# A change to a kernel

A Trainium2 kernel in raw Bass. Each change is traced through the code before it is run; then its result is given, and at the end why.

## The inputs

The reference program's inputs, by name, type and shape:

~~~text
x: float32 [6250, 256]
src: int32 [100000]
dst: int32 [100000]
edge_attr_16: float32 [100000, 16]
edge_attr_4: float32 [100000, 4]
L0_gnn_W_n: float32 [256, 256]
L0_gnn_attn_l: float32 [8, 32, 4]
L0_gnn_attn_r: float32 [8, 32, 4]
L0_gnn_attn_m: float32 [8, 16, 4]
L1_gnn_pW0: float32 [256, 256]
L1_gnn_pb0: float32 [256]
L1_gnn_lW0: float32 [256, 256]
L1_gnn_lb0: float32 [256]
L1_gnn_rW0: float32 [256, 256]
L1_gnn_pW1: float32 [256, 256]
L1_gnn_pb1: float32 [256]
L1_gnn_lW1: float32 [256, 256]
L1_gnn_lb1: float32 [256]
L1_gnn_rW1: float32 [256, 256]
L1_gnn_pW2: float32 [256, 256]
L1_gnn_pb2: float32 [256]
L1_gnn_lW2: float32 [256, 256]
L1_gnn_lb2: float32 [256]
L1_gnn_rW2: float32 [256, 256]
L1_gnn_ln_w: float32 [256]
L1_gnn_ln_b: float32 [256]
~~~

## The kernel

This version passes the check below. Parts that the changes do not touch are left out, as marked.

~~~python
import numpy as np
import concourse.bass as bass
from concourse import mybir
from contextlib import ExitStack
from itertools import count
fp32 = mybir.dt.float32
int32 = mybir.dt.int32
ALU = mybir.AluOpType
ACT = mybir.ActivationFunctionType
AX = mybir.AxisListType
P = 128
N, E, D = 6250, 100000, 256
HEADS, HD, KINDS, FEATS = 8, 32, 4, 16
LAYERS = 3
BLOCKS = -(-N // P)
TILES = 7
# ... lines 17 to 28 stand in the diff
DELAY = 2
STARTS = [SUPER * q // GROUP for q in range(GROUP)]
GROUPS = BLOCKS // GROUP
assert BLOCKS == GROUP * GROUPS and CHUNKS == SUPER * SUPERS and SUPERS == GROUPS
HW = HD + 1
WIDE = HEADS * HW
DENSE = 1536
HALF = 512
PASSES = DENSE // HALF
DENSE_BLOCKS = DENSE // P
PASS_BLOCKS = HALF // P
PITCH = N * P // E
WIDTH = 6
MARGIN = (P - WIDTH * PITCH) // 2
LAST_TILE = -(-E // P)
FIRST_TILE = (DENSE - MARGIN) // PITCH
WORK = -(-(LAST_TILE - FIRST_TILE) // WIDTH)
OWN = FIRST_TILE + -(-(DENSE - PITCH * FIRST_TILE + MARGIN) // (WIDTH * PITCH)) * WIDTH
TURNED = 3 * P
PLACES = CHUNKS * TILES
PLACE_OFF = -FIRST_TILE % WIDTH
PLACE_GROUPS = -(-(PLACES + PLACE_OFF) // WIDTH)
assert PITCH * E == N * P and PITCH * FIRST_TILE + MARGIN <= DENSE
RUN = 48
# ... lines 53 to 57 left out
LINE = CHUNKS * TILES
REAL = E - (P - 1) * LINE
REACH = P + 2 * RUN
SPAN = OWN + 2 * RUN
# ... lines 62 to 69 stand in the diff
LN_EPS = 1e-5
NORM_EPS = 1e-12
SLOPE = 0.2
ROOT_SEED = float(0x5f3759df)
# ... lines 74 to 79 left out
        self.sem, self.buffers = sem, buffers
    def done(self, n):
        return self.buffers + n + 1
    def free(self, n):
        return n + 1
def phase(nc, name, **sems):
    stack = ExitStack()
    made = Mem()
    made.of = {}
    name = f"{name}{next(PHASE_NUMBERS)}"
    for key, buffers in sems.items():
        sem = nc.alloc_semaphore(f"{name}_{key}")
        made.of[key] = sem if buffers is None else Count(sem, buffers)
        if buffers:
            nc.gpsimd.sem_inc(sem, buffers)
    handles = [c.sem if isinstance(c, Count) else c for c in made.of.values()]
    def clear():
        nc.clear_and_free_semaphores(handles)
        nc.all_engine_barrier()
    stack.callback(clear)
    nc.all_engine_barrier()
    return stack, stack.enter_context(nc.Block()), made.of
# ... lines 102 to 106 left out
def setup(nc, m, a):
    stack, block, s = phase(nc, "setup", zeroed=0, iota=0, loaded=None, tr_w=0, wt_done=0, fold=0, done_v=0, dv=0, conv=0,
# ... lines 109 to 111 left out
    with stack:
# ... lines 113 to 124 left out
        def _(sp):
# ... lines 126 to 141 left out
            sp.dma_start(m.right_dram[BLOCKS * P:TABLE], m.zeros).then_inc(s["zstored"], 16)
            sp.wait_ge(s["flag_far"].sem, 1)
            sp.dma_start(m.flag_dram[RUN:RUN + CHUNKS * CHUNK].rearrange("(p n) -> p n", p=P), m.lin_f).then_inc(s["fstored"], 16)
# ... lines 145 to 154 left out
            sp.dma_start(m.keys_dram[RUN + P * P:RUN + P * OWN].rearrange("(t e) -> t e", e=P),
                         m.key_rest[0:OWN - P]).then_inc(s["key_put"], 16)
            sp.dma_start(m.keys_dram[0:RUN].rearrange("(o e) -> o e", o=1), m.no_key[0:1]).then_inc(s["key_put"], 16)
            sp.dma_start(m.keys_dram[RUN + P * OWN:].rearrange("(o e) -> o e", o=1), m.no_key[0:1]).then_inc(s["key_put"], 16)
# ... lines 159 to 181 left out
        loads = 16 * (1 + TILES + 5 * LAYERS + 2 + 10 + 2 * HEADS)
        @block.vector
        def _(dve):
# ... lines 185 to 189 left out
            nc.vector.memset(m.zeros, 0.0).then_inc(s["zrows"].sem, 1)
# ... lines 191 to 194 left out
            nc.vector.tensor_scalar(m.ident[:], m.step[:], 0.0, None, ALU.is_equal).then_inc(s["dv"].sem, 1)
            dve.wait_ge(s["loaded"], loads)
# ... lines 197 to 233 left out
            nc.vector.tensor_copy(m.w_node[:, :, D:D + 2 * HEADS * KINDS],
                                  m.ps[:, 2:4, 0:2 * HEADS * KINDS]).then_inc(s["done_v"].sem, 1)
# ... lines 236 to 243 left out
        def _(pe):
            pe.wait_ge(s["odd"].sem, 3)
            nc.tensor.matmul(m.ps[0:1, 4, 0:1], m.odd[:], m.ones[:], start=True, stop=True).then_inc(s["odd_sum"].sem, 1)
            pe.wait_ge(s["loaded"], loads)
# ... lines 248 to 285 left out
def node_features(nc, m, a):
    stack, block, s = phase(nc, "nodes", x0=None, x1=None, ln_stats=0, ln_mv=0, ln_sqrt=0, ln_rstd=0, ln_shift=0, h=2, trans=2, ht=1,
                            mm=GROUP, evac=4, stored=None, out_free=1, zero=0)
    x_g, table, right = group_rows(a["x"]), group_rows(m.table0), group_rows(m.right_dram[0:BLOCKS * P])
    with stack:
# ... lines 291 to 297 left out
        def _(pool):
            with pool.Fori(0, GROUPS) as g:
                pool.wait_ge(s["evac"].sem, s["evac"].done((g + 1) * GROUP - 1))
                group_dma(pool, table, g, m.table_rows, store=True).then_inc(s["stored"], 16)
                group_dma(pool, right, g, m.right_rows, store=True).then_inc(s["stored"], 16)
# ... lines 303 to 333 left out
        def _(act):
            def norm(g, b, turn):
                act.wait_ge(s["ln_mv"].sem, s["ln_mv"].done(g))
                nc.scalar.activation(m.std[:, b, :], m.mv[:, b, :, 1], ACT.Sqrt, bias=m.eps_ln[:, 0:1]).then_inc(s["ln_sqrt"].sem, 1)
                act.wait_ge(s["ln_shift"].sem, s["ln_shift"].done(g))
                act.wait_ge(s["trans"].sem, s["trans"].free(g))
                for j in range(GROUP):
                    last = nc.scalar.activation(m.h[:, b, j, :], m.x_in[:, b, j, :], ACT.Relu,
                                                bias=m.shift[:, b, j:j + 1], scale=m.rstd[:, b, j:j + 1])
# ... lines 343 to 364 left out
        at = c * TILES + t
# ... lines 366 to 372 left out
def count_piece(nc, dve, m, s, piece):
# ... lines 374 to 377 left out
    counted, before = s["counted"].sem, 5 * r - 2 if r else 0
    if kind == 0:
# ... lines 380 to 383 left out
        nc.vector.tensor_tensor(m.same.rearrange("p (s i) -> p s i", s=RUN_PART),
                                m.keys[:, None, 0:SWEEP].to_broadcast([P, RUN_PART, SWEEP]),
                                moved(m.keys[:], RUN_PART * r + 1, [[1, RUN_PART], [1, SWEEP]]), ALU.is_equal).then_inc(counted, 1)
# ... lines 387 to 396 left out
def place_cells(nc, dve, m, s):
# ... lines 398 to 400 left out
    nc.vector.scalar_tensor_tensor(m.later, m.later, NOWHERE, m.keys[:, RUN:RUN + OWN], ALU.mult, ALU.add).then_inc(counted, 1)
# ... lines 402 to 424 left out
        last = nc.tensor.transpose(m.ps[:, bank, k * P:(k + 1) * P], rows[:, k * P:(k + 1) * P], m.ident[:])
# ... lines 426 to 430 left out
def project_relu(nc, act, m, s, n):
    act.wait_ge(s["evac"].sem, s["evac"].done(n))
    nc.scalar.activation(m.b_msg[:], m.b_msg[:], ACT.Relu).then_inc(s["relu"].sem, 1)
# ... lines 434 to 441 left out
        last = nc.tensor.matmul(m.ps[:, 5, :], m.b_hT[:, k * P:(k + 1) * P], m.w_pr[:, l, k, :], start=(k == 0), stop=(k == 1))
    last.then_inc(s["proj"].sem, 1)
def project_bias(nc, dve, m, s, l, n):
# ... lines 445 to 447 left out
    nc.vector.tensor_tensor(of_block(m.root, n), m.ps[:, 5, D:2 * D], m.bias[:, l, D:2 * D], ALU.add).then_inc(s["evac"].sem, 1)
# ... lines 449 to 463 left out
def norm_sqrt(nc, act, m, s, n):
    act.wait_ge(s["mv"].sem, s["mv"].done(n))
    nc.scalar.activation(m.b_std[:], m.b_mv[:, 1:2], ACT.Sqrt, bias=m.eps_ln[:, 0:1]).then_inc(s["std"].sem, 1)
def norm_apply(nc, act, m, s, rows, func, n):
    act.wait_ge(s["shift"].sem, s["shift"].done(n))
    act.wait_ge(s["h_free"].sem, s["h_free"].free(n))
    nc.scalar.activation(m.b_h[:], rows, func, bias=m.b_shift[:, 0:1], scale=m.b_rstd[:, 0:1]).then_inc(s["h"].sem, 1)
# ... lines 471 to 473 left out
def inverse_sqrt(nc, dve, m, s, n):
    newton, at = s["newton"].sem, newton_steps(n)
    y, half, cube = m.b_inv_norm[:], m.b_half[:], m.b_cube[:]
    nc.vector.tensor_scalar(half, m.b_norm2[:], -0.5, None, ALU.mult)
    nc.vector.tensor_scalar(y.bitcast(int32), m.b_norm2[:].bitcast(int32), 1, None, ALU.logical_shift_right).then_inc(newton, 1)
    dve.wait_ge(newton, at[0])
    nc.vector.tensor_scalar(y.bitcast(int32), y.bitcast(int32), -1.0, ROOT_SEED, ALU.mult, ALU.add).then_inc(newton, 1)
# ... lines 481 to 484 left out
        last = nc.vector.scalar_tensor_tensor(y, cube, 1.5, y, ALU.add, ALU.mult)
        last.then_inc(newton if i + 2 < NEWTON else s["inv_norm"].sem, 1)
class AttentionNodes:
# ... lines 488 to 518 left out
    def vector(nc, dve, m, s):
# ... lines 520 to 522 left out
        def second(n):
# ... lines 524 to 537 left out
            nc.vector.tensor_tensor(m.b_o[:].rearrange("p (h c) -> p h c", c=HD), heads[:, :, 0:HD],
                                    m.b_weight[:, :, None].to_broadcast([P, HEADS, HD]), ALU.mult).then_inc(s["norm"].sem, 1)
# ... lines 540 to 557 left out
class LayerNodes:
# ... lines 559 to 589 left out
                pe.wait_ge(s["at"].sem, s["at"].free(n))
# ... lines 591 to 593 left out
                pe.wait_ge(s["at"].sem, s["at"].done(n))
# ... lines 595 to 631 left out
    def scalar(self, nc, act, m, s):
# ... lines 633 to 640 left out
                nc.scalar.activation(m.b_aT[:], m.ps[:, 0, 0:D], ACT.Copy).then_inc(s["at"].sem, 1)
        def second(n):
            if there(n):
                act.wait_ge(s["o"].sem, s["o"].done(n))
                nc.scalar.activation(m.b_ey[:], m.b_o[:], ACT.Square, accum_out=m.b_norm2[:, 0:1]).then_inc(s["norm2"].sem, 1)
                if not self.final:
                    act.wait_ge(s["inv_norm"].sem, s["inv_norm"].done(n))
                    act.wait_ge(s["htrans"].sem, s["htrans"].free(n))
                    nc.scalar.activation(m.b_h[:], m.b_o[:], ACT.Silu, scale=m.b_inv_norm[:, 0:1]).then_inc(s["h"].sem, 1)
# ... lines 650 to 653 left out
def nodes_alone(nc, m, a, name, nodes):
    stack, block, s = phase(nc, name, **nodes.sems)
# ... lines 656 to 681 left out
    for part in range(PASSES):
# ... lines 683 to 713 left out
def chunk_tiles(q):
    at = FIRST_TILE + q * WIDTH
    return range(at, min(at + WIDTH, LAST_TILE))
def landed(u):
    return 16 * sum(len(chunk_tiles(v % WORK)) for v in range(u % RING, u + 1, RING))
def window_base(q):
    return PITCH * FIRST_TILE - MARGIN + q * WIDTH * PITCH
def ring_pieces(at, cols):
    pieces = []
    while cols > 0:
        some = min(cols, TURNED - at % TURNED)
        pieces.append((at % TURNED, some))
# ... lines 726 to 732 stand in the diff
                            lmm=1, o=1, norm2=0, floor=0, newton=0, inv_norm=0, h=1,
                            htrans=1, ht=1, proj=1, evac=1, relu=0, put0=None, put1=None,
                            stats=0, mv=0, square=0, length=0, shift=0, kept0=None, kept1=None, biased=0, scaled=0, out=1,
# ... lines 736 to 745 left out
    with stack:
        @block.gpsimd
        def _(pool):
            for w in sweeps:
                table_done(pool, w.l)
                for q in range(WORK):
                    u = w.chunk0 + q
                    k = u % RING
                    if u >= RING:
                        pool.wait_ge(s["summed"].sem, s["summed"].done(u - RING))
                    for j, t in enumerate(chunk_tiles(q)):
                        pool.indirect_dma_start(m.wide_ring[:, k, j, :], None, m.tables[w.l],
                                                bass.IndirectOffsetOnAxis(ap=m.src[:, t:t + 1], axis=0)).then_inc(s[f"rows{k}"], 16)
        @block.sync
        def _(sp):
            def stream(w, d):
# ... lines 762 to 764 left out
                sp.dma_start(m.a_rows[:, k, :], m.adj[j * P:(j + 1) * P, half * HALF:(half + 1) * HALF]).then_inc(s[f"stream{k}"], 16)
# ... lines 766 to 804 left out
        def _(pe):
            def sweep_step(w, d):
                u = w.step0 + d
                k, j = u % STREAM, d % BLOCKS
                pe.wait_ge(s[f"stream{k}"], 32 * (u // STREAM + 1))
                if j == 0:
                    pe.wait_ge(s["turned"].sem, s["turned"].free(w.pass0 + d // BLOCKS))
# ... lines 812 to 832 left out
            def combine(w, i, q=None):
# ... lines 834 to 836 left out
                if w.dense(i):
                    pe.wait_ge(s["turned"].sem, s["turned"].done(w.pass0 + n // PASS_BLOCKS))
# ... lines 839 to 861 left out
            for w in sweeps:
# ... lines 863 to 866 left out
                def chunk(q):
# ... lines 868 to 879 left out
                    pe.wait_ge(s[f"rows{u % RING}"], landed(u))
# ... lines 881 to 898 left out
        def _(dve):
            def compare(w, q):
                u, tiles = w.chunk0 + q, chunk_tiles(q)
                dve.wait_ge(s["summed"].sem, s["summed"].free(u))
                nc.vector.tensor_tensor(m.wide_hot[:, u % 2, 0:len(tiles), :], m.iota_ps[:, None, :].to_broadcast([P, len(tiles), P]),
                                        m.dst_at[:, tiles[0]:tiles[-1] + 1][:, :, None].to_broadcast([P, len(tiles), P]),
                                        ALU.is_equal).then_inc(s["onehot"].sem, 1)
# ... lines 906 to 988 left out
        def _(act):
            def keep(w, q):
                u = w.chunk0 + q
                act.wait_ge(s["summed"].sem, s["summed"].done(u))
                act.wait_ge(s["flipped"].sem, s["flipped"].free(u))
                nc.scalar.activation(m.kept_sums[:, u % 2, :], m.ps[:, 6 + u % 2, 0:D], ACT.Copy).then_inc(s["kept"].sem, 1)
            def first(w, i):
# ... lines 996 to 1002 left out
                if w.there(i - 2):
                    u = w.slot0 + i - 2
                    act.wait_ge(s["evac"].sem, s["evac"].done(u))
                    nc.scalar.activation(m.l_msg[:, u % 2, :], m.l_msg[:, u % 2, :], ACT.Relu).then_inc(s["relu"].sem, 1)
            def second(w, i):
# ... lines 1008 to 1010 left out
                if not w.final:
# ... lines 1012 to 1015 left out
                    nc.scalar.activation(m.b_h[:], m.b_o[:], ACT.Silu, scale=m.b_inv_norm[:, 0:1]).then_inc(s["h"].sem, 1)
# ... lines 1017 to 1023 left out
                nc.scalar.activation(m.l_msg[:, i % 2, :], m.b_o[:], ACT.Identity, bias=m.b_shift[:, 0:1],
                                     scale=m.b_inv_norm[:, 0:1]).then_inc(s["h"].sem, 1)
            def turn(w, part):
# ... lines 1027 to 1032 left out
                last.then_inc(s["turned"].sem, 1)
            for w in sweeps:
                turns = 0
                def chunk(q):
# ... lines 1037 to 1040 left out
                    keep(w, q)
                    if i is not None:
                        second(w, i)
                    if turns < PASSES and steps_done(q) >= (turns + 1) * BLOCKS:
                        turn(w, turns)
# ... lines 1046 to 1054 stand in the diff
                            keys=None, zeros=0, zeroed=None, counted=0, built=None)
# ... lines 1056 to 1062 stand in the diff
        slot_at[SUPER * g + STARTS[q] + 2] = n
    slot_at[CHUNKS], slot_at[CHUNKS + 1] = BLOCKS - 2, BLOCKS - 1
    assert len(slot_at) == BLOCKS and max(slot_at) == CHUNKS + 1
    steps = CHUNKS + 6
    def at_step(c, later):
        n = slot_at.get(c - later)
        return [] if n is None else [n]
# ... lines 1070 to 1072 left out
    def edges_in(eng, c):
        eng.wait_ge(s[f"edges{c % EDGES}"], 16 * loads * (c // EDGES + 1))
    def rows_in(eng, c):
        eng.wait_ge(s[f"rows{c % RING}"], 16 * TILES * (c // RING + 1))
    def score_at(c):
        return HEADS + c % SLOTS * TILES * HEADS
    with stack:
        @block.gpsimd
        def _(pool):
            placed = 0
            for c in range(CHUNKS):
# ... lines 1084 to 1094 stand in the diff
            pool.wait_ge(s["built"], 16 * OWN)
        @block.sync
        def _(sp):
# ... lines 1098 to 1115 stand in the diff
                    stored(sp, c)
                sp.wait_ge(s["kept"].sem, s["kept"].done(c))
                sp.dma_start(m.sums[bass.ds(at, P)], m.sums_out[:, c % 2, :]).then_inc(s[f"store{c % 2}"], 16)
            def sums_in(n):
# ... lines 1120 to 1125 left out
                sp.wait_ge(s["x1"].sem, s["x1"].done(n))
                sp.dma_start(block_rows(m.x1, n), m.b_o[:]).then_inc(s["x1_put"], 16)
            def message_out(n):
                sp.wait_ge(s["relu"].sem, s["relu"].done(n))
# ... lines 1130 to 1135 stand in the diff
                for n in range(BLOCKS):
# ... lines 1137 to 1143 stand in the diff
                        sp.wait_ge(s["zeros"].sem, 1)
                    sp.dma_start(block_rows(m.adj, c - ZERO_FROM).rearrange("p (k n) -> p k n", n=ZEROS),
                                 m.zero_rows[:, None, :].to_broadcast([P, DENSE // ZEROS, ZEROS])).then_inc(s["zeroed"], 16)
                if 0 < c <= CHUNKS:
                    window_out(c - 1)
                for n in at_step(c, 0):
                    x1_out(n)
                for n in at_step(c, 4):
# ... lines 1152 to 1158 left out
        def _(pe):
            def kinds_of(c):
                k = c % EDGES
                edges_in(pe, c)
                if c:
                    pe.wait_ge(s["masked"].sem, s["masked"].done(c - 1))
                nc.tensor.matmul(m.ps[:, 0, 0:TILES * 32], m.e_featT[:, k, :], m.attn_edge[:].rearrange("f t c -> f (t c)"),
                                 start=True, stop=False)
                pe.wait_ge(s["oht"].sem, s["oht"].done(c))
                for t in range(TILES):
                    last = nc.tensor.matmul(m.ps[:, 0, t * 32:(t + 1) * 32], m.one_hotT[:, t * P:(t + 1) * P],
                                            m.right[:, k, :], start=False, stop=False)
                last.then_inc(s["right"].sem, 1)
            def left_of(c):
                rows_in(pe, c)
                nc.tensor.matmul(m.ps[:, 0, 0:TILES * 32].rearrange("p (t n) -> p t n", t=TILES), m.ident[:],
                                 m.ring[:, c % RING, :, WIDE:ROW], start=False, stop=True).then_inc(s["kinds"].sem, 1)
# ... lines 1176 to 1181 stand in the diff
                nc.tensor.matmul(m.ps[0:cols, 1, RUN:RUN + P], m.score[:, at:at + cols], m.ident[:], start=True, stop=True)
                nc.tensor.matmul(m.ps[0:cols, 1, RUN + P:REACH], m.score[:, at + HEADS:at + HEADS + cols], m.ident[:, 0:RUN],
                                 start=True, stop=True).then_inc(s["xt"].sem, 1)
            def to_edges(c):
                cols = TILES * HEADS
                pe.wait_ge(s["bwd"].sem, s["bwd"].done(c))
                nc.tensor.transpose(m.ps[:, 1, 512 - cols:512], m.seg_max, m.ident[0:cols, 0:cols]).then_inc(s["mt"].sem, 1)
            def sum_tiles(c, tiles):
                parity, k = c % 2, c % RING
                if tiles[0] == 0:
                    pe.wait_ge(s["denoms"].sem, s["denoms"].done(c))
                    pe.wait_ge(s["weighed"].sem, s["weighed"].done(c))
                    pe.wait_ge(s["onehot"].sem, s["onehot"].done(c))
                    pe.wait_ge(s["kept"].sem, s["kept"].free(c))
                for t in tiles:
                    last = nc.tensor.matmul(m.ps[:, 6 + parity, 0:SUMC], m.one_hot[:, parity, t, :], m.ring[:, k, t, 0:SUMC],
                                            start=(t == 0), stop=(c == 0 and t == TILES - 1))
                if tiles[-1] < TILES - 1:
                    return
                if c:
                    pe.wait_ge(s["kept"].sem, s["kept"].done(c - 1))
                    pe.wait_ge(s["shifted"].sem, s["shifted"].done(c - 1))
                    last = nc.tensor.matmul(m.ps[:, 6 + parity, 0:SUMC], m.shift_mat[:, parity, :], m.sums_out[:, 1 - parity, :],
                                            start=False, stop=True)
                last.then_inc(s["summed"].sem, 1)
# ... lines 1207 to 1211 left out
            def project(n):
                pe.wait_ge(s["ht"].sem, s["ht"].done(n))
                if n:
                    pe.wait_ge(s["evac"].sem, s["evac"].done(n - 1))
                for k in range(2):
# ... lines 1217 to 1250 stand in the diff
                kinds4 = m.ps[:, 0, 0:TILES * 32].rearrange("p (t h n) -> p t h n", t=TILES, n=KINDS)
                prod4 = m.kinds.rearrange("p (t h n) -> p t h n", t=TILES, n=KINDS)
                mask4 = m.e_mask[:, k, :].rearrange("p (t n) -> p t n", n=KINDS)[:, :, None, :].to_broadcast([P, TILES, HEADS, KINDS])
                edges_in(dve, c)
                dve.wait_ge(s["kinds"].sem, s["kinds"].done(c))
                nc.vector.tensor_tensor(prod4, kinds4, mask4, ALU.mult).then_inc(s["masked"].sem, 1)
                dve.wait_ge(s["masked"].sem, s["masked"].done(c))
                nc.vector.tensor_reduce(m.score0, m.kinds.rearrange("p (f n) -> p f n", n=KINDS), AX.X, ALU.add).then_inc(s["red"].sem, 1)
                dve.wait_ge(s["red"].sem, s["red"].done(c))
                last = nc.vector.scalar_tensor_tensor(m.score[:, at:at + cols], m.score0, SLOPE, m.score0, ALU.mult, ALU.max)
                if c % SLOTS == 0:
                    tile = m.score0[:, 0:HEADS]
                    last = nc.vector.scalar_tensor_tensor(m.score[:, HEADS + SLOTS * cols:], tile, SLOPE, tile, ALU.mult, ALU.max)
                if c % SLOTS == SLOTS - 1:
                    tile = m.score0[:, cols - HEADS:]
                    last = nc.vector.scalar_tensor_tensor(m.score[:, 0:HEADS], tile, SLOPE, tile, ALU.mult, ALU.max)
                last.then_inc(s["leaky"].sem, 1)
                nc.vector.memset(m.ring[:, c % RING, :, WIDE:SUMC], 1.0)
            def run_maxima(c):
                k, cols = c % EDGES, TILES * HEADS
                edges_in(dve, c)
                dve.wait_ge(s["xt"].sem, s["xt"].done(c))
                forward = m.ps[0:cols, 1, REACH:2 * REACH]
                nc.vector.tensor_tensor_scan(forward, m.flags[:, k, 0:REACH], m.ps[0:cols, 1, 0:REACH],
                                             -FAR, ALU.add, ALU.max).then_inc(s["fwd"].sem, 1)
                dve.wait_ge(s["fwd"].sem, s["fwd"].done(c))
                nc.vector.tensor_tensor_scan(m.run_max[:, RUN:][:, ::-1], m.flags[:, k, RUN + 1:REACH + 1][:, ::-1],
                                             forward[:, RUN:][:, ::-1], -FAR, ALU.add, ALU.max).then_inc(s["bwd"].sem, 1)
            def below_max(c):
                at, cols = score_at(c), TILES * HEADS
                dve.wait_ge(s["mt"].sem, s["mt"].done(c))
                if c:
                    dve.wait_ge(s["denoms"].sem, s["denoms"].done(c - 1))
                nc.vector.tensor_tensor(m.diff, m.score[:, at:at + cols], m.ps[:, 1, 512 - cols:512],
                                        ALU.subtract).then_inc(s["diff"].sem, 1)
            def shifting(c):
                if c >= 2:
                    dve.wait_ge(s["summed"].sem, s["summed"].done(c - 2))
                nc.vector.tensor_scalar(m.shift_mat[:, c % 2, :], m.step_att, m.shift_by[:, c:c + 1], None,
                                        ALU.is_equal).then_inc(s["shifted"].sem, 1)
            def weigh(c):
                k = c % RING
                dve.wait_ge(s["expd"].sem, s["expd"].done(c))
                weights = m.weights[:, c % 2].rearrange("p (t h) -> p t h", h=HEADS)
                nc.vector.tensor_tensor(ring_heads[k][:, :, :, 0:HD], ring_heads[k][:, :, :, 0:HD],
                                        weights[:, :, :, None].to_broadcast([P, TILES, HEADS, HD]),
                                        ALU.mult).then_inc(s["weighed"].sem, 1)
            def node(n):
# ... lines 1299 to 1309 left out
                nc.vector.tensor_tensor(m.b_o[:].rearrange("p (h c) -> p h c", c=HD), heads[:, :, 0:HD],
                                        m.b_weight[:, :, None].to_broadcast([P, HEADS, HD]), ALU.mult).then_inc(s["norm"].sem, 1)
# ... lines 1312 to 1323 left out
            def biased(n):
                dve.wait_ge(s["proj"].sem, s["proj"].done(n))
                if n:
                    dve.wait_ge(s["put"], 16 * n)
# ... lines 1328 to 1347 stand in the diff
                        count_piece(nc, dve, m, s, piece)
                    elif piece == 3 * RUN_PARTS:
                        place_cells(nc, dve, m, s)
                for n in at_step(c, 1):
                    node_norm(n)
                for n in at_step(c, 0):
                    node(n)
                for n in at_step(c, 4):
# ... lines 1356 to 1366 stand in the diff
                act.wait_ge(s["diff"].sem, s["diff"].done(c))
                if c >= 2:
                    act.wait_ge(s["weighed"].sem, s["weighed"].done(c - 2))
# ... lines 1370 to 1375 stand in the diff
                for t in range(TILES):
                    at = c * TILES + t
                    last = nc.scalar.activation(m.one_hot[:, c % 2, t, :], m.iota_row[:], ACT.Abs,
                                                bias=m.dst_rel[:, at:at + 1], scale=-1.0)
                last.then_inc(s["apart"].sem, 1)
                act.wait_ge(s["apart"].sem, s["apart"].done(c))
                nc.scalar.activation(m.one_hot[:, c % 2], m.one_hot[:, c % 2], ACT.Relu, bias=1.0, scale=-1.0).then_inc(s["onehot"].sem, 1)
            def keep(c):
                act.wait_ge(s["summed"].sem, s["summed"].done(c))
                if c >= 2:
                    act.wait_ge(s[f"store{c % 2}"], 16 * (c // 2))
                nc.scalar.activation(m.sums_out[:, c % 2, :], m.ps[:, 6 + c % 2, 0:SUMC], ACT.Copy).then_inc(s["kept"].sem, 1)
            def normed(n):
# ... lines 1389 to 1391 left out
                nc.scalar.activation(m.b_h[:], m.b_o[:], ACT.Relu, bias=m.b_shift[:, 0:1],
                                     scale=m.b_inv_norm[:, 0:1]).then_inc(s["h"].sem, 1)
            def turned(n):
                act.wait_ge(s["htrans"].sem, s["htrans"].done(n))
                if n:
                    act.wait_ge(s["proj"].sem, s["proj"].done(n - 1))
                nc.scalar.activation(m.b_hT[:], m.ps[:, 4, 0:D], ACT.Copy).then_inc(s["ht"].sem, 1)
# ... lines 1399 to 1416 stand in the diff
    weigh = attend == "sum"
    tiles = CHUNKS * TILES
    with stack:
        @block.sync
        def _(sp):
            with sp.Fori(0, tiles) as t:
                sp.wait_ge(s["edges_free"].sem, s["edges_free"].free(t))
                sp.dma_start(m.g_dst_bc, m.dst_tiles[bass.ds(t, 1)].to_broadcast([P, P])).then_inc(s["edges"], 16)
# ... lines 1425 to 1427 left out
        def _(pool):
            with pool.Fori(0, tiles) as t:
# ... lines 1430 to 1432 left out
                if attend == "max":
                    pool.indirect_dma_start(m.g_right, None, m.right_dram,
                                            bass.IndirectOffsetOnAxis(ap=m.g_dst, axis=0)).then_inc(s["got"], 16)
                if attend == "sum":
                    pool.indirect_dma_start(m.g_max, None, m.max_dram,
                                            bass.IndirectOffsetOnAxis(ap=m.g_dst, axis=0)).then_inc(s["got"], 16)
                width = HEADS if attend == "max" else SUMC if weigh else D
# ... lines 1440 to 1467 left out
        def _(dve):
            with dve.Fori(0, tiles) as t:
                n = [0]
                def link(ins):
                    n[0] += 1
                    ins.then_inc(s["work"].sem, 1)
                    dve.wait_ge(s["work"].sem, total * t + n[0])
# ... lines 1475 to 1487 left out
                if attend == "max":
                    dve.wait_ge(s["scores"].sem, s["scores"].done(t))
                    kinds = m.g_kinds
# ... lines 1491 to 1503 left out
                    nc.vector.tensor_tensor(m.g_wide, wide, m.g_masked[:, None, :].to_broadcast([P, HEADS, P]), ALU.add).then_inc(s["same"].sem, 1)
# ... lines 1505 to 1523 left out
        if weigh:
            @block.scalar
            def _(act):
                with act.Fori(0, tiles) as t:
                    act.wait_ge(s["first"].sem, s["first"].done(t))
                    nc.scalar.activation(m.g_rows[:, 0:WIDE].rearrange("p (h c) -> p h c", c=HW)[:, :, HD],
                                         m.g_score, ACT.Exp, scale=1.0 / 3.0).then_inc(s["expd"].sem, 1)
def load_destinations(nc, m, a):
    stack, block, s = phase(nc, "dests", loaded=None)
# ... lines 1533 to 1537 left out
def any_start(nc, m, a, table, cols, value):
    stack, block, s = phase(nc, "fill", filled=0, stored=None)
# ... lines 1540 to 1549 left out
def build(nc, a):
# ... lines 1551 to 1564 left out
    m.dst_tiles = a["dst_edges"].rearrange("c (t e) -> (c t) e", e=P)
    with ExitStack() as ctx:
        def sb(name, shape, dt=fp32):
            return ctx.enter_context(nc.sbuf_tensor(name, shape, dt))
# ... lines 1569 to 1581 left out
        m.bias = sb("bias", [P, LAYERS, 2 * D])
# ... lines 1583 to 1587 left out
        m.window_p = sb("window_p", [P, CHUNKS])
# ... lines 1589 to 1599 left out
        at = [COUNT_ROOT * D]
        def part(space, cols, dt=fp32):
            view = space[:, at[0]:at[0] + cols]
            at[0] += cols
            return view if dt is fp32 else view.bitcast(dt)
        m.same = part(root, RUN_PART * SWEEP)
        m.later, m.earlier, m.some = part(root, OWN), part(root, OWN), part(root, OWN)
        m.zero_rows = root[:, BLOCKS * D - ZEROS:]
# ... lines 1608 to 1635 left out
        ring_cols = RING * TILES * ROW
        ring = sb("ring", [P, ring_cols])
        m.ring = ring[:].rearrange("p (k t c) -> p k t c", k=RING, t=TILES)
        m.hT = ring[:, 0:size].rearrange("p (j k n) -> p j k n", j=GROUP, k=2)
        m.table_rows = ring[:, size:size + GROUP * ROW].rearrange("p (j c) -> p j c", c=ROW)
        m.right_rows = ring[:, size + GROUP * ROW:size + GROUP * (ROW + 32)].rearrange("p (j c) -> p j c", c=32)
        assert ring_cols >= size + GROUP * (ROW + 32)
        at[0] = 0
        m.w_nodeT = part(ring, 2 * D).rearrange("p (j n) -> p j n", j=2)
        m.dst = part(ring, CHUNKS * TILES, int32)
        m.lin_a = part(ring, CHUNKS * TILES, int32)
        m.lin_b = part(ring, CHUNKS * TILES, int32)
        m.lin_f = part(ring, CHUNKS * TILES)
        m.first_all = part(ring, CHUNKS, int32)
        m.first_f = part(ring, CHUNKS)
        m.zeros = part(ring, HEADS * KINDS)
        m.last_all = part(ring, CHUNKS, int32)
        m.floor_all = part(ring, CHUNKS, int32)
        m.lin_c = part(ring, LINE, int32)
        m.far_flags = part(ring, 2 * RUN)
        m.key = part(ring, OWN)
        m.key_far = part(ring, OWN)
        m.key_rows = part(ring, P)
        m.key_rest = part(ring, P)
        m.no_key = part(ring, RUN)
        m.odd_all = part(ring, 2 * CHUNKS * TILES + 3 * CHUNKS + LINE)
# ... lines 1662 to 1665 left out
        m.odd_run = m.odd_all[:, CHUNKS * TILES + 3 * CHUNKS:CHUNKS * TILES + 3 * CHUNKS + LINE]
        m.odd_at = m.odd_all[:, CHUNKS * TILES + 3 * CHUNKS + LINE:]
        m.odd_low = part(ring, CHUNKS * TILES)
# ... lines 1669 to 1678 stand in the diff
        m.flags = part(work, EDGES * (REACH + 1))[0:TILES * HEADS].rearrange("p (k e) -> p k e", k=EDGES)
        m.e_mask = part(work, EDGES * TILES * KINDS).rearrange("p (k e) -> p k e", k=EDGES)
        m.right = part(work, EDGES * HEADS * KINDS).rearrange("p (k e) -> p k e", k=EDGES)
        m.kinds = part(work, TILES * 32)
        m.score0 = part(work, TILES * HEADS)
# ... lines 1684 to 1690 stand in the diff
        m.kept_sums = part(work, 2 * D).rearrange("p (k n) -> p k n", k=2)
# ... lines 1692 to 1699 stand in the diff
        m.g_same, m.g_masked = part(work, P), part(work, P)
        m.g_dst_bc = part(work, P, int32)
        m.g_featT = part(work, P)[0:FEATS]
        m.g_scoreT = part(work, P)[0:HEADS]
        m.g_wide = part(work, HEADS * P).rearrange("p (h e) -> p h e", h=HEADS)
        m.g_mask, m.g_right, m.g_kinds = part(work, KINDS), part(work, 32), part(work, 32)
        m.g_score0, m.g_score, m.g_max = part(work, HEADS), part(work, HEADS), part(work, HEADS)
        m.g_src, m.g_dst, m.g_once = part(work, 1, int32), part(work, 1, int32), part(work, 1, int32)
        m.g_dstf, m.g_dups = part(work, 1), part(work, 1)
# ... lines 1709 to 1715 stand in the diff
        irregular = nc.values_load(m.irregular[0:1, 0:1], min_val=0, max_val=3 * CHUNKS * CHUNK + P * 3 * CHUNKS)
        with nc.If(irregular < 1):
            attention(nc, m, a)
            layers(nc, m, a)
# ... lines 1720 to 1731 left out
def kernel(**inputs):
# ... lines 1733 to 1735 left out
    rows = CHUNKS * CHUNK
# ... lines 1737 to 1741 left out
    floor = np.zeros((1, CHUNKS + 1), np.int32)
# ... lines 1743 to 1776 left out
~~~

## The check

Each version is built for the chip and then run in the instruction-level simulator with its race detector on. The run must end, and the outputs must be finite and agree with the reference within bounds. A version can fail by a data race, a semaphore race, a deadlock, NaN or inf, wrong values, a read of memory that it has not written, or a refusal by the build. The simulator fills memory that was never written with NaN and refuses most reads of bytes that still belong to an earlier tile.

## Change 1, to the kernel above

~~~diff
--- before.py
+++ after.py
@@ -17,12 +17,13 @@
 CHUNK = TILES * P
 CHUNKS = -(-E // CHUNK)
 SLOTS = 4
-RING = 5
+RING = 6
 EDGES = 6
+ENDS = 3
+HELD = 5
 assert CHUNKS % SLOTS == 0
 TABLE = BLOCKS * P + P
 FALL = 128
-BEFORE = 4
 SUPER = 16
 SUPERS = CHUNKS // SUPER
 GROUP = 7
@@ -62,8 +63,7 @@
 SWEEP = OWN + RUN
 NOWHERE = float(1 << 24)
 STREAM = 6
-WORK_COLS = 9744
-ZERO_FROM, BUILD_FROM, BUILD_EACH = 1, 54, 4
+ZERO_FROM, BUILD_FROM = 1, 54
 ROW = WIDE + HEADS * KINDS
 SUMC = WIDE + 1
 FAR = 1.0e30
@@ -726,7 +726,7 @@
         at, cols = at + some, cols - some
     return pieces
 def layers(nc, m, a):
-    stack, block, s = phase(nc, "layers", rows0=None, rows1=None, rows2=None, rows3=None, rows4=None,
+    stack, block, s = phase(nc, "layers", rows0=None, rows1=None, rows2=None, rows3=None, rows4=None, rows5=None,
                             consts=0, places=None, onehot=0, summed=2, kept=2, flipped=2, merged=1,
                             stream0=None, stream1=None, stream2=None, stream3=None, stream4=None, stream5=None,
                             streamed=STREAM, turned=1,
@@ -1046,9 +1046,10 @@
                         turns += 1
                 w.walk(chunk, lambda i: first(w, i), lambda i: second(w, i))
 def attention(nc, m, a):
-    stack, block, s = phase(nc, "attend", rows0=None, rows1=None, rows2=None, rows3=None, rows4=None,
+    stack, block, s = phase(nc, "attend", rows0=None, rows1=None, rows2=None, rows3=None, rows4=None, rows5=None,
+                            ends0=None, ends1=None, ends2=None,
                             edges0=None, edges1=None, edges2=None, edges3=None, edges4=None, edges5=None, consts=0,
-                            oht=0, right=1, kinds=1, masked=0, red=0, leaky=0, xt=1, fwd=0, bwd=0, mt=1, diff=1,
+                            distance=0, oht=0, right=1, kinds=1, masked=0, red=0, leaky=0, xt=1, fwd=0, bwd=0, mt=1, diff=1,
                             expd=2, denoms=0, weighed=0, apart=0, onehot=0, shifted=0, summed=2, kept=2, store0=None, store1=None,
                             sums=None, floors=0, recips=0, norm=0, x1=0, stats=0, mv=0, var=0, newton=0, inv_norm=0, shift=0,
                             h=0, x1_put=None, htrans=0, ht=0, proj=0, evac=0, relu=0, put=None,
@@ -1056,7 +1057,7 @@
     featT = a["edge_attr_16"]
     mask = a["edge_attr_4"]
     ring_heads = [m.ring[:, k, :, 0:WIDE].rearrange("p t (h c) -> p t h c", c=HW) for k in range(RING)]
-    loads = 5
+    loads = 4
     slot_at = {}
     for n in range(BLOCKS - 2):
         g, q = divmod(n + 2, GROUP)
@@ -1084,11 +1085,11 @@
                 if c >= RING:
                     pool.wait_ge(s["summed"].sem, s["summed"].done(c - RING))
                 gather_chunk(pool, m, s, c, c % RING, ROW, m.table0)
-                if c >= BUILD_FROM and placed < OWN:
+                if c >= BUILD_FROM:
                     if not placed:
                         pool.wait_ge(s["counted"].sem, COUNTED + 2)
                         pool.wait_ge(s["zeroed"], 16 * BLOCKS)
-                    last = min(OWN, placed + BUILD_EACH)
+                    last = OWN * (c + 1 - BUILD_FROM) // (CHUNKS - BUILD_FROM)
                     place_edges(pool, m, s, range(placed, last))
                     placed = last
             assert placed == OWN
@@ -1098,18 +1099,21 @@
             def load(c):
                 k = c % EDGES
                 if c >= EDGES:
-                    sp.wait_ge(s["oht"].sem, s["oht"].done(c - EDGES))
                     sp.wait_ge(s["right"].sem, s["right"].done(c - EDGES))
                     sp.wait_ge(s["masked"].sem, s["masked"].done(c - EDGES))
                     sp.wait_ge(s["bwd"].sem, s["bwd"].done(c - EDGES))
                 first = window(sp, m, c)
                 sem = s[f"edges{k}"]
-                sp.dma_start(m.dst_bc[:, k, :], a["dst_edges"][c:c + 1].to_broadcast([P, CHUNK])).then_inc(sem, 16)
                 sp.dma_start(m.right[:, k, :], m.right_dram[bass.ds(first, P)]).then_inc(sem, 16)
                 sp.dma_start(m.e_featT[:, k, :], featT[c:c + 1].rearrange("o f e -> (o f) e")).then_inc(sem, 16)
                 sp.dma_start(m.e_mask[:, k, :], mask[c:c + 1].rearrange("o p n -> (o p) n")).then_inc(sem, 16)
                 sp.dma_start(m.flags[:, k, :], bass.AP(tensor=m.flag_dram.tensor, offset=m.flag_dram.offset + c * CHUNK,
                                                        ap=[[P, TILES], [0, HEADS], [1, REACH + 1]])).then_inc(sem, 16)
+            def load_ends(c):
+                k = c % ENDS
+                if c >= ENDS:
+                    sp.wait_ge(s["oht"].sem, s["oht"].done(c - ENDS))
+                sp.dma_start(m.dst_bc[:, k, :], a["dst_edges"][c:c + 1].to_broadcast([P, CHUNK])).then_inc(s[f"ends{k}"], 16)
             def window_out(c):
                 at = window(sp, m, c)
                 if c:
@@ -1130,6 +1134,8 @@
                 sp.dma_start(block_rows(m.tables[0], n), m.b_msg[:]).then_inc(s["put"], 16)
             for c in range(EDGES - 1):
                 load(c)
+                if c < ENDS:
+                    load_ends(c)
             sp.dma_start(m.keys[:], bass.AP(tensor=m.keys_dram.tensor, offset=m.keys_dram.offset,
                                             ap=[[OWN, P], [1, SPAN]])).then_inc(s["keys"], 16)
             def after_store(c):
@@ -1137,7 +1143,11 @@
                     if load_after(n) == c:
                         sums_in(n)
             for c in range(steps):
+                if c == 0:
+                    load_ends(ENDS)
+                    load_ends(ENDS + 1)
                 if c + EDGES - 1 < CHUNKS:
+                    load_ends(c + EDGES - 1)
                     load(c + EDGES - 1)
                 if ZERO_FROM <= c < ZERO_FROM + BLOCKS:
                     if c == ZERO_FROM:
@@ -1176,6 +1186,8 @@
             def to_heads(c):
                 if c + 1 < CHUNKS:
                     pe.wait_ge(s["leaky"].sem, s["leaky"].done(c + 1))
+                else:
+                    pe.wait_ge(s["diff"].sem, s["diff"].done(c - 1))
                 at, cols = score_at(c), TILES * HEADS
                 nc.tensor.matmul(m.ps[0:cols, 1, 0:RUN], m.score[:, at - HEADS:at - HEADS + cols], m.ident[:, P - RUN:P],
                                  start=True, stop=True)
@@ -1217,34 +1229,27 @@
                     last = nc.tensor.matmul(m.ps[:, 5, :], m.b_hT[:, k * P:(k + 1) * P], m.w_pr[:, 0, k, :],
                                             start=(k == 0), stop=(k == 1))
                 last.then_inc(s["proj"].sem, 1)
-            kinds_of(0)
-            left_of(0)
-            kinds_of(1)
-            for c in range(steps):
-                if c + 1 < CHUNKS:
-                    left_of(c + 1)
+            for c in range(-4, steps):
                 if 0 < c <= CHUNKS:
-                    sum_tiles(c - 1, range(BEFORE))
-                if c < CHUNKS:
-                    to_heads(c)
-                if c + 2 < CHUNKS:
-                    kinds_of(c + 2)
-                if c < CHUNKS:
-                    to_edges(c)
-                if 0 < c <= CHUNKS:
-                    sum_tiles(c - 1, range(BEFORE, TILES))
+                    sum_tiles(c - 1, range(HELD, TILES))
+                if 0 <= c + 1 < CHUNKS:
+                    to_heads(c + 1)
+                if 0 <= c + 3 < CHUNKS:
+                    kinds_of(c + 3)
+                if 0 <= c < CHUNKS:
+                    sum_tiles(c, range(2))
+                if 0 <= c + 1 < CHUNKS:
+                    to_edges(c + 1)
+                if 0 <= c + 3 < CHUNKS:
+                    left_of(c + 3)
+                if 0 <= c < CHUNKS:
+                    sum_tiles(c, range(2, HELD))
                 for n in at_step(c, 3):
                     project(n)
                 for n in at_step(c, 2):
                     turn(n)
         @block.vector
         def _(dve):
-            def other_side(c):
-                edges_in(dve, c)
-                if c:
-                    dve.wait_ge(s["right"].sem, s["right"].done(c - 1))
-                nc.vector.tensor_tensor(m.one_hotT, m.dst_bc[:, c % EDGES, :], m.window_ps[:, c:c + 1].to_broadcast([P, CHUNK]),
-                                        ALU.is_equal).then_inc(s["oht"].sem, 1)
             def score_of(c):
                 k = c % EDGES
                 at, cols = score_at(c), TILES * HEADS
@@ -1328,20 +1333,16 @@
                 nc.vector.tensor_tensor(m.b_msg[:], m.ps[:, 5, 0:D], m.bias[:, 0, 0:D], ALU.add)
                 nc.vector.tensor_tensor(m.root[:, n, :], m.ps[:, 5, D:2 * D], m.bias[:, 0, D:2 * D], ALU.add).then_inc(s["evac"].sem, 1)
             nc.vector.memset(m.score, 0.0)
-            nc.vector.tensor_copy(m.window_ps, m.window_p[:])
+            nc.vector.memset(m.zero_rows, 0.0).then_inc(s["zeros"].sem, 1)
             nc.vector.tensor_copy(m.step_att, m.step[:]).then_inc(s["consts"].sem, 1)
             dve.wait_ge(s["consts"].sem, 1)
-            other_side(0)
-            other_side(1)
-            nc.vector.memset(m.zero_rows, 0.0).then_inc(s["zeros"].sem, 1)
-            score_of(0)
-            for c in range(steps):
-                if c + 1 < CHUNKS:
-                    score_of(c + 1)
-                if c + 2 < CHUNKS:
-                    other_side(c + 2)
-                if c < CHUNKS:
-                    run_maxima(c)
+            for c in range(-4, steps):
+                if 0 <= c + 2 < CHUNKS:
+                    score_of(c + 2)
+                if 0 <= c < CHUNKS:
+                    weigh(c)
+                if 0 <= c + 1 < CHUNKS:
+                    run_maxima(c + 1)
                 if c >= COUNT_FROM and (c - COUNT_FROM) % 2 == 0:
                     piece = (c - COUNT_FROM) // 2
                     if piece < 3 * RUN_PARTS:
@@ -1356,11 +1357,10 @@
                     if n == BLOCKS - ZEROS // D:
                         dve.wait_ge(s["zeroed"], 16 * BLOCKS)
                     biased(n)
-                if c < CHUNKS:
-                    below_max(c)
-                    if c:
-                        shifting(c)
-                    weigh(c)
+                if 0 <= c + 1 < CHUNKS:
+                    below_max(c + 1)
+                    if c + 1:
+                        shifting(c + 1)
         @block.scalar
         def _(act):
             def soften(c):
@@ -1370,6 +1370,14 @@
                 nc.scalar.activation(m.weights[:, c % 2], m.diff, ACT.Exp, scale=1.0 / 3.0).then_inc(s["expd"].sem, 1)
                 nc.scalar.activation(ring_heads[c % RING][:, :, :, HD], m.diff.rearrange("p (t h) -> p t h", h=HEADS), ACT.Exp,
                                      scale=1.0 / 3.0).then_inc(s["denoms"].sem, 1)
+            def other_side(c):
+                act.wait_ge(s[f"ends{c % ENDS}"], 16 * (c // ENDS + 1))
+                if c:
+                    act.wait_ge(s["right"].sem, s["right"].done(c - 1))
+                nc.scalar.activation(m.one_hotT, m.dst_bc[:, c % ENDS, :], ACT.Abs, bias=m.window_p[:, c:c + 1],
+                                     scale=-1.0).then_inc(s["distance"].sem, 1)
+                act.wait_ge(s["distance"].sem, s["distance"].done(c))
+                nc.scalar.activation(m.one_hotT, m.one_hotT, ACT.Relu, bias=1.0, scale=-1.0).then_inc(s["oht"].sem, 1)
             def own_side(c):
                 if c >= 2:
                     act.wait_ge(s["summed"].sem, s["summed"].done(c - 2))
@@ -1399,18 +1407,21 @@
             def positive(n):
                 act.wait_ge(s["evac"].sem, s["evac"].done(n))
                 nc.scalar.activation(m.b_msg[:], m.b_msg[:], ACT.Relu).then_inc(s["relu"].sem, 1)
-            for c in range(steps):
-                if c < CHUNKS:
-                    own_side(c)
-                    soften(c)
+            for c in range(-4, steps):
+                if 0 < c <= CHUNKS:
+                    keep(c - 1)
+                for n in at_step(c, 3):
+                    turned(n)
+                if 0 <= c + 1 < CHUNKS:
+                    own_side(c + 1)
+                if 0 <= c + 4 < CHUNKS:
+                    other_side(c + 4)
                 for n in at_step(c, 1):
                     normed(n)
-                if 0 < c <= CHUNKS:
-                    keep(c - 1)
-                for n in at_step(c, 2):
-                    turned(n)
                 for n in at_step(c, 4):
                     positive(n)
+                if 0 <= c + 1 < CHUNKS:
+                    soften(c + 1)
 def any_tile(nc, m, a, name, cols, table, into, attend):
     stack, block, s = phase(nc, name, edges=None, edges_free=1, index=0, got=None, scores=0, sT=0, sTc=0, rowmax=0,
                             same=0, first=0, uniq=0, work=0, ready=0, put=None, summed=0, merged=0, expd=0)
@@ -1669,10 +1680,13 @@
         m.base_all = part(ring, PLACE_GROUPS * WIDTH)
         m.place = m.base_all[:, PLACE_OFF:PLACE_OFF + PLACES]
         assert at[0] <= ring_cols
-        work = sb("attention_work", [P, WORK_COLS])
+        attend_cols = CHUNK + ENDS * CHUNK + EDGES * P + REACH + EDGES * (REACH + 1 + TILES * KINDS + HEADS * KINDS) \
+            + TILES * 32 + 2 * TILES * HEADS + SLOTS * TILES * HEADS + 2 * HEADS
+        layer_cols = STREAM * D + 2 * HALF + 2 * WIDTH * P + 2 * D + 2 * TURNED + 2 * D + CHUNKS * TILES
+        work = sb("attention_work", [P, max(attend_cols, layer_cols)])
         at[0] = 0
         m.one_hotT = part(work, CHUNK)
-        m.dst_bc = part(work, EDGES * CHUNK, int32).rearrange("p (k e) -> p k e", k=EDGES)
+        m.dst_bc = part(work, ENDS * CHUNK, int32).rearrange("p (k e) -> p k e", k=ENDS)
         m.e_featT = part(work, EDGES * P)[0:TILES * FEATS].rearrange("p (k e) -> p k e", k=EDGES)
         m.run_max = part(work, REACH)[0:TILES * HEADS]
         m.seg_max = m.run_max[:, RUN:RUN + P]
@@ -1684,7 +1698,6 @@
         m.score = part(work, SLOTS * TILES * HEADS + 2 * HEADS)
         m.diff = part(work, TILES * HEADS)
         at[0] = 0
-        m.a_rows = part(work, STREAM * HALF).rearrange("p (k e) -> p k e", k=STREAM)
         m.m_rows = part(work, STREAM * D).rearrange("p (k e) -> p k e", k=STREAM)
         m.agg_t = part(work, 2 * HALF).rearrange("p (k e) -> p k e", k=2)
         m.wide_hot = part(work, 2 * WIDTH * P).rearrange("p (k t n) -> p k t n", k=2, t=WIDTH)
@@ -1692,8 +1705,11 @@
         m.turned_sums = part(work, 2 * TURNED).rearrange("p (k n) -> p k n", k=2)
         m.l_msg = part(work, 2 * D).rearrange("p (k n) -> p k n", k=2)
         m.dst_at = part(work, CHUNKS * TILES)
-        m.wide_ring = ring[:, 0:RING * WIDTH * D].rearrange("p (k t c) -> p k t c", k=RING, t=WIDTH)
-        assert RING * WIDTH * D <= ring_cols
+        assert at[0] == layer_cols
+        at[0] = 0
+        m.wide_ring = part(ring, RING * WIDTH * D).rearrange("p (k t c) -> p k t c", k=RING, t=WIDTH)
+        m.a_rows = part(ring, STREAM * HALF).rearrange("p (k e) -> p k e", k=STREAM)
+        assert at[0] <= ring_cols
         at[0] = 0
         m.g_scores = root[:, 0:CHUNKS * TILES * HEADS].rearrange("p (t h) -> p t h", h=HEADS)
         m.g_rows, m.g_old = part(work, ROW), part(work, SUMC)
@@ -1709,7 +1725,7 @@
         m.dst_all = part(work, CHUNKS * TILES, int32)
         m.ps = ctx.enter_context(nc.psum_tensor("ps", [P, 8, 512], fp32))
         m.weights = m.ps[:, 2, 0:2 * 64].rearrange("p (k e) -> p k e", k=2)[:, :, 0:TILES * HEADS]
-        m.step_att, m.window_ps = m.ps[:, 3, 0:P], m.ps[:, 3, P:P + CHUNKS]
+        m.step_att = m.ps[:, 3, 0:P]
         m.iota_ps = m.ps[:, 1, 0:P]
         setup(nc, m, a)
         node_features(nc, m, a)
~~~

### Trace

1. Hunks in order.
- Constants: `RING` 5→6, new `ENDS` 3 and `HELD` 5; `BEFORE`, `WORK_COLS` and `BUILD_EACH` go.
- `layers`: semaphore `rows5`.
- `attention`: `rows5`, `ends0..2`, `distance`; `loads` 5→4.
- Pool: edge placement spread proportionally over chunks 54..111.
- SP: `dst_bc` moves into `load_ends`, three slots; prologue and step order.
- PE: `to_heads` gets an else wait; loop skewed from -4, `sum_tiles` in three parts.
- DVE: `other_side` removed, `weigh` moved, loop skewed.
- ACT: `other_side` added (Abs, then Relu), loop skewed; `turned` moves from offset 2 to 3.
- Storage: `work` resized, `dst_bc` 3 slots, `a_rows` into `ring`, `window_ps` gone.

2. Sizes. CHUNKS = 112, CHUNK = 896, HW = 33, WIDE = 264, ROW = 296, REACH = 224. The attention parts sum to 896+2688+768+224+1350+168+192+224+56+240+56 = 6862, which equals `attend_cols`. The layer parts sum to 1536+1024+1536+512+768+512+784 = 6672, so `assert at[0] == layer_cols` holds. `work` is 6862 columns, 2882 fewer; `ring` is 6·7·296 = 12432, 2072 more. SBUF shrinks. The layer views in `ring` take 9216+3072 = 12288 ≤ 12432. The printed `g_` views total about 2.3k columns and fit.

3. Does `a_rows` clobber anything in `ring`? The printed ring views belong to setup, node features and attention gathers; layers is a later phase, opened with `nc.all_engine_barrier()`. `wide_ring` and `a_rows` are consecutive parts and do not overlap. `landed(u)` and the `summed` wait are written in `RING`, and `rows5` exists. Closed.

4. `load_ends`. Chunks 0..2 go without a wait; chunk 3 goes to slot 0 after `oht` ≥ 1, and ACT waits ends0 ≥ 16·(3//3+1) = 32. Chunk 4 waits oht(1). At SP step c, chunk c+5 waits oht(c+2), done at ACT step c-2. The slot's only reader is the Abs, and `oht` follows it through `distance`. One DMA at a time is in flight per semaphore. `load` issues exactly 4 DMAs, matching `16 * loads`; its remaining waits right, masked and bwd cover `right`, `e_featT`, `e_mask` and `flags`.

5. Is ACT's `other_side` legal and equal to the old compare? It computes relu(1 − |window_p − dst|): 1 on equality of integers, else 0; indices near 6250 are exact in fp32. `window_p` is an SBUF [P,1] bias, the source from which `window_ps` was copied. The input is int32; the Trainium skill gives ScalarE fp32 internal compute and does not list integer input dtypes, and the same buffer was an int32 operand for DVE. The two ops are joined by a `distance` wait. Overwriting `one_hotT` waits right(c-1), after PE's last read.

6. PE start. Step -3: kinds_of(0) waits oht(0) (ACT step -4), then left_of(0). Step -2: kinds_of(1) waits masked(0), from DVE score_of(0) at step -2, which needs kinds(0). Step -1: to_heads(0) waits leaky(1) from DVE score_of(1) at -1, needing left_of(1) at -2. Then kinds_of(2), to_edges(0) after bwd(0), left_of(2). No cycle.

7. Middle step c = 40. PE: sum_tiles(39, 5..6) needs kept(38), from ACT step 39, and shifted for chunk 39, from DVE step 38. to_heads(41) needs leaky(42), DVE's first item. kinds_of(43) needs masked(42) and oht(43), ACT step 39. sum_tiles(40, 0..1) needs weighed(40), DVE's second item, and denoms(40) and onehot(40), both ACT step 39. ACT step 40: keep(39) and own_side(41) wait summed(39); other_side(44) waits right(43); soften(41) waits diff(41), DVE's late item. No wait points to a later item that depends on it. DVE's shifting(41) waits summed(39), PE's first item.

8. PSUM bank 1: does to_heads(c+1) write while DVE reads `mt` of chunk c? It waits leaky(c+2), a DVE instruction issued after below_max(c); the skill calls VectorE's queue strict FIFO. At to_heads(111) there is no next leaky, and the new `else` waits diff(110). Closed by that line.

9. Bank 2: soften(c+1) writes `weights` while weigh(c) could read the same bank. It waits diff(c+1), and DVE issues weigh(c) earlier in the same step, so the read is over. weigh(c+1) waits expd(c+1). Bank 0 is guarded by masked/kinds; banks 6 and 7 by kept/summed. Bank 0's open group and the split sums lie in different banks, so no start flag clears another group's bits.

10. Ring and score slots. gather(c+3) waits summed(c-3), finished at PE step c-2, so left_of(c+3) does not block on itself. The slot's last writers precede `weighed`/`denoms`, which precede `summed`. score_of(c+2) overwrites score slot (c-2)%4, last read by to_heads(c-1); DVE has already passed xt(c). `seg_max` is rewritten only after xt of the next chunk, which PE issues after the transpose.

11. Node tail. Slots end at 111, 112, 113 for n = 46, 47, 48. turned(47) is at ACT 115 and project(47) at PE 115 waits ht(47) before turn(48) writes bank 4. turned(48) at 116 waits proj(47), from 115. normed(48) at 114 may need htrans(47): PE 114 runs project(46) after ht(46), which ACT issues first at 114. biased(48) is at 117 < 118. No cycle.

12. Pool placement. OWN = 187 + 2·6 = 199. Chunk 54 places 199//58 = 3, so `if not placed` runs once; chunk 111 gives 199. Before its first placing the Pool waits `COUNTED + 2` with gathers only up to 54 issued. Can DVE still finish counting? gather(55) is needed by PE step 52 left_of(55), so DVE halts at score_of(55), the head of step 53. Earlier it halted at the head of step 54. The count must therefore end by step 52, one step sooner than before. `zeroed` ends at SP step 49 and fits. The last counting step is COUNT_FROM + 6·RUN_PARTS.

13. `COUNT_FROM` and `RUN_PARTS` stand in lines left out, so whether it is at most 52 cannot be read. Only a value of exactly 53 would newly deadlock, since the old code already required at most 53.

14. Prologue on DVE: `zero_rows` is now memset before the `consts` copy; SP still waits `zeros` ≥ 1. `step_att` is still guarded by the `consts` wait.

15. Weighing. No printed line yields a fault. The riskiest new access is PE's rewrite of bank 1 ahead of DVE's `mt` read at the last chunk, closed by `pe.wait_ge(s["diff"].sem, s["diff"].done(c - 1))`. What remains open is the counting deadline of step 12, a deadlock only for one unseen value. The forecast is a pass.

Verdict before the run: it passes the check (chance of passing: 70 in 100).

### Result

The version passed the check. It also gave the right result on a Trainium2 chip.

## Why change 1 passed

A near version failed with a data race:

~~~text
PsumBankConflict: PSUM bank conflict (core 0): DVE READ(ps) and the earlier PE WRITE(ps) both use PSUM bank 1, partitions 0-31, and nothing orders them: the earlier instruction is PE instruction #2719 and engine DVE is only synchronized with PE instructions through #2708.
Prior Instruction I-12734 :  PE Matmult out=[dt.float32@ps_set+688:[[4096, 56], [1, 48]]] in=[dt.float32@ident_set:[[128, 128], [1, 48]], dt.float32@attention_work_set+6750:[[6862, 128], [1, 56]]] start_tensor_calc=True stop_tensor_calc=True tile_size=(128, 64) tile_position=(0, 0)  update:S[attend2_xt]++1
[cut]
~~~

From that version to this one:

~~~diff
--- before.py
+++ after.py
@@ -1187,4 +1187,6 @@
                 if c + 1 < CHUNKS:
                     pe.wait_ge(s["leaky"].sem, s["leaky"].done(c + 1))
+                else:
+                    pe.wait_ge(s["diff"].sem, s["diff"].done(c - 1))
                 at, cols = score_at(c), TILES * HEADS
                 nc.tensor.matmul(m.ps[0:cols, 1, 0:RUN], m.score[:, at - HEADS:at - HEADS + cols], m.ident[:, P - RUN:P],
@@ -1415,8 +1417,8 @@
                 if 0 <= c + 4 < CHUNKS:
                     other_side(c + 4)
+                for n in at_step(c, 1):
+                    normed(n)
                 for n in at_step(c, 4):
                     positive(n)
-                for n in at_step(c, 1):
-                    normed(n)
                 if 0 <= c + 1 < CHUNKS:
                     soften(c + 1)
~~~

The easiest place to break is PSUM bank 1 at the last chunk. `to_edges(110)` leaves its transpose there, `below_max(110)` reads it on DVE, and `to_heads(111)` rewrites the bank.

For earlier chunks `to_heads(c)` waits `leaky` of c+1. DVE issues that score after `below_max(c - 1)`, and the Trainium skill's PSUM page calls the VectorE queue strict FIFO. Chunk 111 has no successor, so only `pe.wait_ge(s["diff"].sem, s["diff"].done(c - 1))` orders the rewrite.

The near version lacks that `else`. Its message names a PE write at `ps_set+688`: 688 − 512 = 176 = RUN + P, the third matmul of `to_heads`. The score operand at 6750 lies 184 past the score start 6566, and 184 = 16 + 3·56, so c % 4 = 3, as for 111. The DVE read is not named; `below_max(110)` is likely. The swap of `normed` and `positive` touches nothing in the message.

The kernel before the change had no such wait either. There `sum_tiles(c - 1, range(BEFORE))` came ahead of `to_heads(c)` and waited `weighed` of c−1, which DVE issues after `below_max(c - 1)`. The new order puts `sum_tiles(c, range(2))` after `to_heads(c + 1)`, so that cover is lost. The rule comes from the message and the skill's bank-collision section.

The trace in hindsight. Step 8 decided it: it found the missing successor at chunk 111 and the `else` that replaces it, and the near run fails exactly without that line. It did not say that the reordered `sum_tiles` had removed the older cover.



Steps 12 and 13 left the counting deadline open because `COUNT_FROM` and `RUN_PARTS` are left out; the pass shows that this build does not deadlock there. Step 5 left the int32 input of the Abs on ScalarE open; the simulator pass and the separate correct chip run settle it for this kernel.

To carry over. When a loop is skewed so that a PSUM rewrite moves ahead of a wait that used to cover the previous reader, check the last trip, where a guard such as `if c + 1 < CHUNKS` drops the replacement wait.
